# A change to a kernel

A Trainium2 kernel in raw Bass. Each change is traced through the code before it is run; then its result is given, and at the end why.

## The inputs

From the reference program:

~~~python
kernel_name = 'mk_hybrid_d1_jaxref_r8_3d8558'
~~~

The reference program's inputs, by name, type and shape:

~~~text
L0_attn_a_x: float32 [2, 2048, 128]
L0_attn_a_wq: float32 [1, 128, 128]
L0_attn_a_wk: float32 [1, 128, 128]
L0_attn_a_wv: float32 [1, 128, 128]
L0_attn_a_wo: float32 [1, 128, 128]
L0_attn_b_Wq: float32 [128, 1024]
L0_attn_b_Wk: float32 [128, 1024]
L0_attn_b_Wv: float32 [128, 1024]
L0_attn_b_Wf: float32 [128, 1024]
L0_attn_b_Wb: float32 [128, 16]
L0_attn_b_A_log: float32 [16]
L0_attn_b_dt_bias: float32 [1024]
L0_attn_b_Wg: float32 [128, 1024]
L0_attn_b_bg: float32 [1024]
L0_attn_b_Wo: float32 [1024, 128]
L0_attn_b_norm_w: float32 [64]
L0_ffn_W_r: float32 [128, 128]
L0_ffn_W_k: float32 [128, 128]
L0_ffn_W_v: float32 [128, 128]
L0_ffn_mu_r: float32 [128]
L0_ffn_mu_k: float32 [128]
~~~

## The kernel

This version passes the check below. Parts that the changes do not touch are left out, as marked.

~~~python
from contextlib import ExitStack
import numpy as np
import concourse.bass as bass
from concourse import mybir
F32 = mybir.dt.float32
F32R = mybir.dt.float32r
ALU = mybir.AluOpType
ACT = mybir.ActivationFunctionType
AX = mybir.AxisListType
P = 128
B, T, C = 2, 2048, 128
NT = T // P
GT = 4
G = GT * P
NG = T // G
H, D = 16, 64
HD = H * D
NP = H // 2
# ... lines 19 to 24 left out
C_IDENT, C_LAG, C_STRICT, C_NEG, C_TPOS = (k * P for k in range(5))
# ... lines 26 to 43 left out
        self.mhalf = sb(name + "mhalf", [P, tiles])
# ... lines 45 to 51 left out
    def tile(self, g, j):
        return self.X[:, bass.ds(g.b * NT + g.n * self.tiles + j, 1), :]
# ... lines 54 to 86 left out
    def tile(self, g, j):
        return self.X[:, bass.ds(j * NT + g.m, 1), :]
def qkv_phase(nc, io, X, const, qk_hi, qk_lo, V):
    ctx = ExitStack()
    with ctx:
        sb = lambda name, shape, dt=F32: ctx.enter_context(nc.sbuf_tensor("qkv_" + name, shape, dt))
        sem = lambda name: ctx.enter_context(nc.semaphore("qkv_" + name))
# ... lines 94 to 104 left out
        mhalf = sb("mhalf", [P, GT])
# ... lines 106 to 123 left out
        GROUPS = B * NG
# ... lines 125 to 128 left out
        def exists(g):
            return not isinstance(g.m, int) or 0 <= g.m < GROUPS
# ... lines 131 to 232 left out
        def _(eng):
# ... lines 234 to 240 left out
            def copy_x(g):
                eng.wait_ge(xt_full, g.count(1, 1))
                if late(g):
                    eng.wait_ge(v_full, g.count(1, -1))
                    eng.wait_ge(pr_full[3], g.count(1, -1))
                eng.activation(xT[:, g.b, :], xt_ps[g.b][:, :], ACT.Copy).then_inc(xt_copied, 1)
                eng.activation(x_hi[:, g.b, :], xt_ps[g.b][:, :], ACT.Copy).then_inc(xt_copied, 1)
# ... lines 248 to 307 left out
def attention_phase(nc, io, X, const, qk_hi, qk_lo, V, w5_hi, w5_lo, ffn_weights, tables, next_norm):
    ctx = ExitStack()
    with ctx:
        sb = lambda name, shape, dt=F32: ctx.enter_context(nc.sbuf_tensor("at_" + name, shape, dt))
        sem = lambda name: ctx.enter_context(nc.semaphore("at_" + name))
# ... lines 313 to 315 left out
        PARTS = 10
        WIDTH = 5 * HD // (B * PARTS)
# ... lines 318 to 341 left out
        o_full, total_step, o_ready = sem("o_full"), sem("total_step"), sem("o_ready")
# ... lines 343 to 370 left out
        def ring(b, job):
# ... lines 372 to 400 left out
        def _(eng):
# ... lines 402 to 411 left out
            def split_w5(b, k):
                eng.wait_ge(w5_loaded[k % 2], 16 * (b * (PARTS // 2) + k // 2 + 1))
                part = bass.ds((b * PARTS + k) * WIDTH, WIDTH)
# ... lines 415 to 504 left out
        def _(eng):
# ... lines 506 to 531 left out
            def residual(b, n):
                k, before = ring(b, ("wo", n, 0))
                eng.wait_ge(t_full[k], before + 1)
                xt = X[:, bass.ds(b * NT + n, 1), :]
# ... lines 536 to 561 left out
        def _(eng):
            def exponentials(b, n):
# ... lines 564 to 570 left out
                for j in range(blocks(n)):
                    k, width = bank(n, j), min(G, (n + 1) * P - j * G)
                    eng.activation(probs[:, n % 2, j * G:j * G + width], s_ps[:, k * G:k * G + width], ACT.Exp, bias=ntop[:, n % 2, 1:2],
                                   scale=1.0 / C, accum_out=psums[:, n % 2, j:j + 1]).then_inc(exp_ready, 1)
# ... lines 575 to 624 left out
def ffn_phase(nc, X, const, weights, norm, name, out=None, tables=None, next_norm=None):
# ... lines 626 to 628 left out
    with ctx:
        sb = lambda what, shape, dt=F32: ctx.enter_context(nc.sbuf_tensor(name + what, shape, dt))
        sem = lambda what: ctx.enter_context(nc.semaphore(name + what))
# ... lines 632 to 649 left out
        GROUPS = B * NG
# ... lines 651 to 654 left out
        def exists(g):
            return not isinstance(g.m, int) or 0 <= g.m < GROUPS
# ... lines 657 to 716 left out
        def _(eng):
# ... lines 718 to 720 left out
            def copy_x(g):
                eng.wait_ge(xt_full, g.count(1, 1))
                if late(g):
                    eng.wait_ge(k_full, g.count(1, -1))
                    eng.wait_ge(r_full, g.count(1, -1))
                    eng.activation(xT[:, g.b, 0:1], xT[:, g.b, G:G + 1], ACT.Copy).then_inc(carried, 1)
                    eng.wait_ge(carried, g.count(1, -1))
                eng.activation(xT[:, g.b, 1:1 + G], xt_ps[g.b][:, :], ACT.Copy).then_inc(xt_ready, 1)
                eng.wait_ge(xt_ready, g.count(1, 1))
                eng.activation(x_hi[:, g.b, :], xT[:, g.b, :], ACT.Copy).then_inc(hi_ready, 1)
# ... lines 731 to 740 left out
            def slot(g):
# ... lines 742 to 746 left out
                if tables is not None and isinstance(g.m, int):
                    if g.m < 2:
                        tables.scalar_heads(eng, range(g.m * H // 2, (g.m + 1) * H // 2))
                    elif GROUPS - 2 <= g.m < GROUPS:
                        half = g.m - (GROUPS - 2)
# ... lines 752 to 756 left out
        def _(eng):
# ... lines 758 to 782 left out
            def values(g):
# ... lines 784 to 787 left out
                mm.then_inc(o_full, 1)
# ... lines 789 to 796 left out
                    keys(g.later(-1))
            run_slots(eng, slot)
PROJ = [("k", 0), ("k", 1), ("v", 0), ("v", 1), ("q", 0), ("q", 1), ("f", 0), ("f", 1), ("g", 0), ("g", 1)]
# ... lines 800 to 806 stand in the diff
def chunk(c):
    return slice(c * L, (c + 1) * L)
def w5_part(dst, w5, k):
    kind, half = PROJ[k // 2]
    if kind not in "fg":
        return dst, w5[:, k * HALF:(k + 1) * HALF]
    base, odd, part = PROJ.index((kind, 0)) * G, half, k % 2
    src = w5[:, base + part * G:base + (part + 1) * G].rearrange("c (j o d) -> c j o d", j=4, o=2)
    return dst.rearrange("c (j d) -> c j d", j=4), src[:, :, odd, :]
class Ring:
    def __init__(self, jobs, has, steps, banks):
        self.banks = banks
        self.place = {}
        had = [0] * banks
        for m in steps:
            for job in jobs:
                if has(m, job):
                    bank = len(self.place) % banks
                    self.place[m, job] = bank, had[bank]
                    had[bank] += 1
    def turn(self, m, job):
        return self.place[m, job]
class LinearTables:
# ... lines 830 to 835 left out
        self.rates_loaded, self.loaded, self.rate_step, self.rate_ready, self.decay_exp, self.decay_ready, self.w_ready, self.cleared, self.ones_set = (
            sem("lt_" + n) for n in (
            "rates_loaded", "loaded", "rate_step", "rate_ready", "decay_exp", "decay_ready", "w_ready",
            "cleared", "ones_set"))
    def make_room(self, nc, sb):
        with ExitStack() as whole:
            self.w_out = whole.enter_context(nc.sbuf_tensor("lt_w_out", [P, NP, P], F32))
        self.w_out_lo = sb("lt_w_out_lo", [P, NP, P], F32R)
        self.w_out_hi = sb("lt_w_out_hi", [P, NP, P], F32R)
# ... lines 845 to 848 left out
        self.decay = sb("lt_decay", [P, H, L])
        self.decay_q = sb("lt_decay_q", [P, NP, L])
        self.decay_k = sb("lt_decay_k", [P, H])
# ... lines 852 to 857 stand in the diff
        self.state = sb("lt_state", [P, B, NP, D])
    def sync_rates(self, eng):
        src = self.io["a_log"].rearrange("(o n) -> o n", o=1).broadcast_to([P, H])
        eng.dma_start(self.rate[:, :], src).then_inc(self.rates_loaded, 16)
        for half in range(2):
            src = self.io["a_log_pairs"][half:half + 1, :].broadcast_to([D, NP])
            eng.dma_start(self.rate_col[half * D:(half + 1) * D, :], src).then_inc(self.rates_loaded, 16)
    LOADS = 15
    def sync(self, eng):
        io, loaded = self.io, self.loaded
        for half in range(2):
            rows = slice(half * D, (half + 1) * D)
            for odd in range(2):
                chunks = slice(odd * NP // 2, (odd + 1) * NP // 2)
                for row, where in (("dt_bias", self.bias_f), ("bg", self.bias_g)):
                    src = io[row].rearrange("(i h o d) -> d h o i", h=2, o=2, d=D)
                    eng.dma_start(where[rows, chunks], src[:, half, odd, :], allow_slow_non_contiguous=True).then_inc(loaded, 16)
# ... lines 875 to 890 left out
    def scalar_heads(self, eng, heads):
        for h in heads:
            eng.activation(self.decay[:, h, :], self.lag[:, :], ACT.Exp,
                           scale=self.rate[:, h:h + 1]).then_inc(self.decay_exp, 1)
    def scalar_pairs(self, eng, pairs):
        for r in pairs:
            eng.activation(self.decay_q[:, r, :], self.const[:, C_TPOS:C_TPOS + L], ACT.Exp,
                           scale=self.rate_col[:, r:r + 1]).then_inc(self.decay_exp, 1)
    def scalar_rest(self, eng):
        for c, left in enumerate((C_LAG + L, C_LEFT)):
            eng.activation(self.decay_k[chunk(c), :], self.rate[chunk(c), :], ACT.Exp,
                           scale=self.const[chunk(c), left:left + 1]).then_inc(self.decay_exp, 1)
        eng.activation(self.decay_s[:, :], self.rate_col[:, :], ACT.Exp, scale=float(L)).then_inc(self.decay_exp, 1)
    def gpsimd_strict(self, eng):
        eng.wait_ge(self.decay_exp, H)
        strict = self.strict[:, :].unsqueeze(1).broadcast_to([P, H, L])
        eng.tensor_tensor(self.decay[:, :, :], self.decay[:, :, :], strict, ALU.mult).then_inc(self.decay_ready, 1)
    def gpsimd_clear(self, eng):
# ... lines 909 to 919 stand in the diff
                eng.memset(self.pick[rows, r, 2 * low + r:2 * low + r + 1], 1.0).then_inc(self.ones_set, 1)
                eng.memset(self.pick[rows, 2 + r, 2 * r + low:2 * r + low + 1], 1.0).then_inc(self.ones_set, 1)
        eng.wait_ge(self.ones_set, 8)
        for odd in range(2):
            parts = [self.const[0:32, C_IDENT + at:C_IDENT + at + H].rearrange("p (i r) -> p i r", r=4)[:, :, 2 * odd:2 * odd + 2]
                     .unsqueeze(3).broadcast_to([32, 4, 2, D]) for at in (0, H)]
            where = self.spread[0:32, 4 * odd:4 * odd + 4, :].rearrange("p i (h e) -> p i h e", h=2)
            eng.tensor_tensor(where, parts[0], parts[1], ALU.add).then_inc(self.ones_set, 1)
        eng.wait_ge(self.ones_set, 10)
    def vector(self, eng):
        eng.wait_ge(self.loaded, 16 * self.LOADS)
        eng.tensor_scalar(self.w_out[:, :, :], self.w_out[:, :, :], self.norm_w[:, 0:1], 4.0, ALU.mult, ALU.mult).then_inc(self.w_ready, 1)
        eng.tensor_scalar(self.bias_f[:, :], self.bias_f[:, :], -0.5, None, ALU.mult).then_inc(self.w_ready, 1)
        eng.tensor_scalar(self.bias_g[:, :], self.bias_g[:, :], 0.5, None, ALU.mult).then_inc(self.w_ready, 1)
class LastFfn:
# ... lines 935 to 947 left out
    GROUPS = B * NG
# ... lines 949 to 1009 left out
    def copy_x(self, eng, g):
        b = g % 2
        eng.wait_ge(self.xt_full, g + 1)
        if g == 0:
            eng.wait_ge(self.set_up, 1)
        if g >= 2:
            eng.wait_ge(self.k_full, g - 1)
            eng.wait_ge(self.r_full, g - 1)
            eng.activation(self.xT[:, b, 0:1], self.xT[:, b, G:G + 1], ACT.Copy).then_inc(self.carried, 1)
            eng.wait_ge(self.carried, g - 1)
        eng.activation(self.xT[:, b, 1:1 + G], self.banks["xt"][:, :], ACT.Copy).then_inc(self.xt_ready, 1)
        eng.wait_ge(self.xt_ready, g + 1)
        eng.activation(self.x_hi[:, b, :], self.xT[:, b, :], ACT.Copy).then_inc(self.hi_ready, 1)
# ... lines 1023 to 1027 left out
    def square(self, eng, g):
# ... lines 1029 to 1031 left out
        if g >= 2:
            eng.wait_ge(self.o_full, g - 1)
        eng.activation(self.k_act[:, g % 2, :], self.k_pos[:, g % 2, :], ACT.Square).then_inc(self.k_act_ready, 1)
    def clear(self, eng):
        eng.memset(self.xT[:, :, 0:1], 0.0).then_inc(self.set_up, 1)
    def low_part(self, eng, g):
        eng.wait_ge(self.hi_ready, g + 1)
        eng.tensor_tensor(self.x_lo[:, g % 2, :], self.xT[:, g % 2, :], self.x_hi[:, g % 2, :].bitcast(F32), ALU.subtract).then_inc(self.lo_ready, 1)
    def roots(self, eng, g):
        self.norm.inverse_roots(eng, Tile(0, g))
def linear_phase(nc, X, const, w5_hi, w5_lo, tables, norm, next_norm, weights, out):
    ctx = ExitStack()
    with ctx:
        sb = lambda what, shape, dt=F32: ctx.enter_context(nc.sbuf_tensor("la_" + what, shape, dt))
        sem = lambda what: ctx.enter_context(nc.semaphore("la_" + what))
# ... lines 1047 to 1053 stand in the diff
        xT = sb("xT", [P, W])
        x_hi = sb("x_hi", [P, 2, W], F32R)
        x_lo = sb("x_lo", [P, 2, W], F32R)
        qT = sb("qT", [P, NP, W])
        f = sb("f", [P, NP, W])
        kT = sb("kT", [P, B, NP, P])
        qdT = sb("qdT", [P, B, NP, P])
# ... lines 1061 to 1063 left out
        with ExitStack() as before_scaling:
            sq = before_scaling.enter_context(nc.sbuf_tensor("la_sq", [P, NP, W], F32))
            gate = before_scaling.enter_context(nc.sbuf_tensor("la_gate", [P, NP, W], F32))
        u_hi = sb("u_hi", [P, NP, W], F32R)
        u_lo = sb("u_lo", [P, NP, W], F32R)
        sq_k = next_norm.xn[:, :, :].rearrange("p b g -> p (b g)")
        ssk = sb("ssk", [P, B * H])
        beta = sb("beta", [P, B * H])
        coef = sb("coef", [P, B * H])
# ... lines 1073 to 1079 stand in the diff
        ps = [psum(f"ps{r}") for r in range(BANKS)]
        o_ps = [psum(f"o_ps{r}") for r in range(2)]
# ... lines 1082 to 1088 stand in the diff
        k, v = [None, None], [None, None]
        with ExitStack() as keys_and_values:
            for odd in range(2):
                for where, what in ((k, "k"), (v, "v")):
                    where[odd] = keys_and_values.enter_context(nc.sbuf_tensor(f"la_{what}{odd}", [P, B, HD], F32))
        ffn = LastFfn(nc, X, const, weights, next_norm, out,
                      lambda what, shape, dt=F32: ctx.enter_context(nc.sbuf_tensor("f2_" + what, shape, dt)),
                      lambda what: ctx.enter_context(nc.semaphore("f2_" + what)),
                      {"xt": s_ps[1], "k": s_ps[0], "r": o_ps[0], "o": o_ps[1]})
        def exists(m):
            return 0 <= m < NT
        def has(m, job):
            if job == "xt":
                return exists(m + 2)
            if job in ("su", "sT", "sB", "y", "yt") or job[0] == "b" and job != "be":
                return exists(m - 1)
            if job in ("be", "s00", "s01") or job[0] in "kqv":
                return exists(m + 1)
# ... lines 1107 to 1119 stand in the diff
                eng.wait_ge(read[bank], before)
            return bank
        def written(eng, m, job):
            bank, before = ring.turn(m, job)
            eng.wait_ge(full[bank], before + 1)
            return bank
        def taken(eng, m, job):
            bank, before = ring.turn(m, job)
            eng.wait_ge(read[bank], before + 1)
        def tile(b):
            return slice(b * P, (b + 1) * P)
        def part(b, c):
            return slice(b * P + c * L, b * P + (c + 1) * L)
        def by_head(ap):
            return ap.rearrange("p (h d) -> p h d", d=D)
        def over_d(ap):
            return ap.unsqueeze(2).broadcast_to([P, H, D])
        def two(bank):
# ... lines 1138 to 1143 stand in the diff
            def turn_x(n):
                bank = free(eng, n - 2, "xt")
                eng.wait_ge(norm.ready, B * (n + 1))
# ... lines 1147 to 1160 left out
            def by_token(m, job):
                n, b, half = m + 1, int(job[1]) // 2, int(job[1]) % 2
                if job == "k0":
                    eng.wait_ge(s["xlo_ready"], n + 1)
                bank = free(eng, m, job)
                at = (AT_K if job[0] == "k" else AT_V) + half * G
                three(ps[bank][:, :], (x_hi[:, n % 2, tile(b)], x_lo[:, n % 2, tile(b)]),
                      (w5_hi[:, at:at + G], w5_lo[:, at:at + G])).then_inc(full[bank], 1)
# ... lines 1169 to 1176 left out
            def turn_k(m, b):
                for half in range(2):
                    taken(eng, m, f"k{2 * b + half}")
                banks = [free(eng, m, f"kT{2 * b + c}") for c in range(2)]
                for r in range(NP):
                    for c, bank in enumerate(banks):
                        mm = eng.transpose(ps[bank][:, r * L:(r + 1) * L], k[(m + 1) % 2][chunk(c), b, r * P:(r + 1) * P], ident[chunk(c), chunk(c)])
                        if r == NP - 1:
                            mm.then_inc(full[bank], 1)
# ... lines 1186 to 1198 left out
            def attend(m, b, turn):
                if turn == 0:
                    eng.wait_ge(s["vb_ready"], B * m + b + 1)
                    if m > 0 or b > 0:
                        eng.wait_ge(s["u_ready"], 2 * (B * m + b))
                    for odd in range(2):
                        taken(eng, scored(m, b), f"s{b}{odd}")
                else:
                    eng.wait_ge(s["attended"], 2 * (B * m + b) + 1)
                for i in range(4):
                    for h in (4 * i, 4 * i + 1, 4 * i + 2, 4 * i + 3):
                        rows, own = place_of(h)[1], (turn + h) % 2
                        mm = eng.matmul(o_ps[h % 2][rows, part(i, own)], v[m % 2][chunk(own), b, h * D:(h + 1) * D], pT[chunk(own), h, :],
                                        start=(i == 0 and turn == 0), stop=False, skip_group_check=True)
                mm.then_inc(s["attended"], 1)
# ... lines 1214 to 1220 stand in the diff
                    eng.wait_ge(up_read[0], B * m + b + 1)
                for i in range(4):
                    for h in (4 * i, 4 * i + 3, 4 * i + 2, 4 * i + 1):
                        rows, own = place_of(h)[1], slice(h % 2 * D, (h % 2 + 1) * D)
                        mm = eng.matmul(o_ps[h % 2][rows, part(i, c)], state[own, b, h // 2, :], qdT[own, b, h // 2, chunk(c)],
                                        start=False, stop=True, skip_group_check=True)
                mm.then_inc(s["o_full" if c else "recalled"], 1)
            def update(*which):
# ... lines 1229 to 1233 left out
                for h in range(H):
                    rows, cols = slice((h % 2) * D, (h % 2 + 1) * D), slice(h * D, (h + 1) * D)
                    for m, b, c in which:
                        mm = eng.matmul(s_ps[c][rows, (h // 2) * D:(h // 2 + 1) * D], k[m % 2][chunk(c), b, cols], v[m % 2][chunk(c), b, cols],
                                        start=True, stop=True)
                        if h == H - 1:
                            mm.then_inc(up_full[c], 1)
            def sum_squares(m, job):
                bank = free(eng, m, job)
                if job == "sq":
                    if m == 0:
                        eng.wait_ge(tables.ones_set, 10)
                    eng.wait_ge(s["qsq_ready"], 2 * (m + 1))
                else:
                    eng.wait_ge(s["usq_ready"], B * m)
                for r in range(2):
# ... lines 1250 to 1256 stand in the diff
                bank = free(eng, m, "sT")
                for b in range(B):
# ... lines 1259 to 1265 stand in the diff
                mm.then_inc(full[bank], 1)
            def spread_scales(m, j):
                if j == 0:
                    taken(eng, m, "sB")
                bank = free(eng, m, f"b{j}")
                for r in range(2):
                    mm = eng.matmul(ps[bank][:, r * W:(r + 1) * W], spread[:, 2 * j + r, :], scT[:, :], start=True, stop=True)
                mm.then_inc(full[bank], 1)
            def project_out(m):
                if m == 1:
                    eng.wait_ge(s["w_lo_ready"], 1)
# ... lines 1277 to 1290 left out
            def step(m):
                prv, now, nxt = exists(m - 1), exists(m), exists(m + 1)
# ... lines 1293 to 1303 left out
                if nxt:
# ... lines 1305 to 1308 left out
                    by_token(m, "v1")
                if now:
                    attend(m, 0, 0)
                if nxt:
                    turn_k(m, 0)
# ... lines 1314 to 1319 stand in the diff
                if now and nxt:
                    update((m, 0, 1), (m, 1, 0))
                elif now:
# ... lines 1323 to 1338 stand in the diff
                if nxt:
                    by_token(m, "v2")
                    by_token(m, "v3")
# ... lines 1342 to 1345 left out
                if now:
                    by_feature(m, "g0")
                    by_feature(m, "g1")
                if prv:
# ... lines 1350 to 1365 stand in the diff
                    ffn.turn(eng, 1)
                if now:
                    recall(m, 1, 1)
                if now and nxt:
# ... lines 1370 to 1379 left out
            eng.wait_ge(s["u_ready"], 2 * B * NT)
# ... lines 1381 to 1407 left out
        def _(eng):
            def decayed(m, b):
                if m > 0 or b > 0:
                    eng.wait_ge(s["attended"], 2 * (B * m + b))
                for odd in range(2):
# ... lines 1413 to 1426 stand in the diff
            def add_totals(m):
                taken(eng, m - 1, "sq")
                bank = written(eng, m, "su")
                eng.tensor_tensor(total[:, :], ps[bank][:, 0:W], ssq[:, :], ALU.add).then_inc(read[bank], 1)
            def gather_totals(m):
# ... lines 1432 to 1443 stand in the diff
                part = u[:, 2 * j:2 * j + 2, :]
                eng.tensor_tensor(part, two(bank), part, ALU.mult).then_inc(read[bank], 1)
            def low_u(m, j):
                eng.wait_ge(s["uhi_ready"], 4 * (m - 1) + j + 1)
                part = slice(2 * j, 2 * j + 2)
                eng.tensor_tensor(u_lo[:, part, :], u[:, part, :], u_hi[:, part, :].bitcast(F32), ALU.subtract).then_inc(s["ulo_ready"], 1)
            def sum_k(n, b):
                eng.wait_ge(s["ksq_ready"], B * n + b + 1)
                if b == 0 and n > 0:
                    eng.wait_ge(s["coef_step"], 3 * n)
                eng.tensor_reduce(ssk[:, b * H:(b + 1) * H], by_head(sq_k), AX.X, ALU.add).then_inc(s["ksq_summed"], 1)
            def guard_k(n):
                eng.wait_ge(s["ksq_summed"], B * (n + 1))
                eng.tensor_scalar(ssk[:, :], ssk[:, :], L2_EPS ** 2, 4.0, ALU.max, ALU.mult).then_inc(s["ssk_ready"], 1)
            def gate_o(m, b):
                eng.wait_ge(s["o_full"], B * m + b + 1)
# ... lines 1460 to 1462 left out
                for odd in range(2):
                    part = slice(odd * NP // 2, (odd + 1) * NP // 2)
# ... lines 1465 to 1471 left out
            def new_state(m, b, c):
                eng.wait_ge(up_full[c], B * m + b + 1)
                if c == 0:
                    eng.wait_ge(s["recalled"], B * m + b + 1)
                eng.wait_ge(s["faded_second" if c else "faded_first"], B * m + b + 1)
                eng.tensor_tensor(state[:, b, :, :], s_ps[c][:, :].rearrange("p (r e) -> p r e", r=NP), faded[:, b, :, :],
                                  ALU.add).then_inc(up_read[c], 1)
            def residual(m):
# ... lines 1480 to 1482 left out
                eng.tensor_tensor(xs, ys, xs, ALU.add).then_inc(read[bank], 1)
            def normalize(n):
                written(eng, n - 4, "xt")
                norm.normalize(eng, Tile(0, n))
            def split_w_out():
# ... lines 1488 to 1504 stand in the diff
                    ffn.moments(eng, 2)
                    ffn.moments(eng, 3)
                if now:
                    new_state(m, 0, 0)
                    decayed(m, 1)
# ... lines 1510 to 1531 stand in the diff
                if now:
                    gate_o(m, 0)
                if m >= -1 and exists(m + 3):
# ... lines 1535 to 1538 left out
                if prv:
                    residual(m)
                if m == LAST:
                    ffn.normalize(eng, 2)
# ... lines 1543 to 1550 stand in the diff
                step(m)
            gate_u(LAST, 0)
            add_totals(NT)
# ... lines 1554 to 1560 stand in the diff
            scale_u(NT, 2)
            low_u(NT, 1)
            scale_u(NT, 3)
            low_u(NT, 2)
# ... lines 1565 to 1582 left out
        @block.scalar
        def _(eng):
            def silu_token(m, job):
# ... lines 1586 to 1599 stand in the diff
            def gates(m, kind, j):
                where, bias = (f, bias_f) if kind == "f" else (gate, bias_g)
                if j == 0 and m > 0:
                    if kind == "f":
                        eng.wait_ge(s["u_ready"], 2 * B * m)
                    else:
                        eng.wait_ge(s["ug_ready"], B * m)
                        written(eng, m, "y")
                bank = written(eng, m, f"{kind}{j}")
                for r in range(2):
                    c = 2 * j + r
                    act = eng.activation(where[:, c, :], ps[bank][:, r * W:(r + 1) * W], ACT.Tanh, bias=bias[:, c:c + 1], scale=0.5)
# ... lines 1612 to 1617 stand in the diff
                eng.wait_ge(tables.w_ready, 1)
                eng.activation(tables.w_out_hi[:, :, :], tables.w_out[:, :, :], ACT.Copy).then_inc(s["w_hi_ready"], 1)
            def copy_kT(m, j):
                b, c = j // 2, j % 2
                bank = written(eng, m, f"kT{j}")
                eng.activation(kT[:, b, :, chunk(c)], ps[bank][:, :].rearrange("p (r t) -> p r t", r=NP), ACT.Copy).then_inc(read[bank], 1)
# ... lines 1624 to 1629 left out
            def copy_x(n):
                if n > 0:
                    eng.wait_ge(s["xlo_ready"], n)
                    written(eng, n - 2, "be")
                bank = written(eng, n - 2, "xt")
                eng.activation(xT[:, :], ps[bank][:, 0:W], ACT.Copy).then_inc(s["xt_ready"], 1)
                eng.activation(x_hi[:, n % 2, :], ps[bank][:, 0:W], ACT.Copy).then_inc(read[bank], 1)
            def beta_tanh(n):
                if n > 0:
                    eng.wait_ge(s["coef_step"], 3 * n)
                bank = written(eng, n - 1, "be")
                eng.activation(beta[:, :], ps[bank][:, 0:B * H], ACT.Tanh, scale=0.5).then_inc(read[bank], 1)
            def square_k(n, b):
                taken(eng, n - 1, f"k{2 * b + 1}")
# ... lines 1644 to 1653 stand in the diff
                if prv:
                    square_u(m - 1, 1)
                if now:
                    for j in range(4):
                        gates(m, "f", j)
                if nxt:
# ... lines 1660 to 1675 stand in the diff
                if nxt:
                    silu_token(m, "v2")
                if prv:
                    high_u(m, 2)
# ... lines 1680 to 1704 stand in the diff
                step(m)
            square_u(LAST, 1)
            ffn.square(eng, 0)
            ffn.copy_x(eng, 2)
# ... lines 1709 to 1727 left out
        def _(eng):
# ... lines 1729 to 1734 left out
            def coefficients(n):
                taken(eng, n - 1, "be")
                eng.tensor_tensor(beta[:, :], beta[:, :], ones[:, :], ALU.add).then_inc(s["coef_step"], 1)
# ... lines 1738 to 1740 left out
                eng.tensor_tensor(coef[:, :], ssk[:, :], mhalf[:, :], ALU.pow).then_inc(s["coef_step"], 1)
                eng.wait_ge(s["coef_step"], 3 * n + 2)
                eng.tensor_tensor(coef[:, :], coef[:, :], beta[:, :], ALU.mult).then_inc(s["coef_step"], 1)
            def weigh_v(n, b):
# ... lines 1745 to 1747 left out
                own = by_head(v[n % 2][:, b, :])
                eng.tensor_tensor(own, own, over_d(coef[:, b * H:(b + 1) * H]), ALU.mult).then_inc(s["vb_ready"], 1)
            def decay_keys(n, b):
                eng.wait_ge(s["ksq_ready"], B * n + b + 1)
                for half in range(2):
# ... lines 1753 to 1765 stand in the diff
                elif m > 0:
                    eng.wait_ge(up_read[1], B * (m - 1) + b + 1)
                over_e = decay_s[:, :].unsqueeze(2).broadcast_to([P, NP, D])
# ... lines 1769 to 1798 stand in the diff
                    weigh_v(m + 1, 1)
                if now and nxt:
                    fade(m, 1, 1)
                if exists(m + 2):
                    low_x(m + 2)
                if m == LAST - 2:
# ... lines 1805 to 1811 stand in the diff
            step(STEPS[0])
            tables.gpsimd_clear(eng)
            tables.gpsimd_selectors(eng)
            for m in STEPS[1:-1]:
# ... lines 1816 to 1829 left out
def build(nc, io, out):
    ctx = ExitStack()
    with ctx:
        sb = lambda name, shape, dt=F32: ctx.enter_context(nc.sbuf_tensor(name, shape, dt))
        X = sb("X", [P, B * NT, C])
# ... lines 1835 to 1837 left out
        sem = lambda name: ctx.enter_context(nc.semaphore(name))
        weights = FfnWeights(io, sb, sem)
        tables = LinearTables(io, const, sb, sem)
# ... lines 1841 to 1852 left out
def constants():
# ... lines 1854 to 1862 left out
    half = C // 2
# ... lines 1864 to 1867 left out
def kernel(**inputs):
# ... lines 1869 to 1896 left out
    io = {n: nc.dram_tensor("in_" + n, v.shape, mybir.dt.from_np(v.dtype), kind="ExternalInput").ap() for n, v in arrays.items()}
# ... lines 1898 to 1901 left out
~~~

## The check

Each version is built for the chip and then run in the instruction-level simulator with its race detector on. The run must end, and the outputs must be finite and agree with the reference within bounds. A version can fail by a data race, a semaphore race, a deadlock, NaN or inf, wrong values, a read of memory that it has not written, or a refusal by the build. The simulator fills memory that was never written with NaN and refuses most reads of bytes that still belong to an earlier tile.

## Change 1, to the kernel above

~~~diff
--- before.py
+++ after.py
@@ -800,7 +800,6 @@
 W = B * P
 HALF = G // 2
 L = P // 2
-ROOT_STEPS = 3
 AT_K, AT_V, AT_Q, AT_F, AT_G = (k * HD for k in range(5))
 def place_of(h):
     return (h % 2) * (NP // 2) + h // 4, slice((h // 2) % 2 * D, ((h // 2) % 2 + 1) * D)
@@ -852,6 +851,7 @@
         self.decay_s = sb("lt_decay_s", [P, NP])
         self.mhalf = sb("lt_mhalf", [P, B * H])
         self.ones = sb("lt_ones", [P, B * H])
+        self.zeros = sb("lt_zeros", [P, B, H])
         self.pick = sb("lt_pick", [P, 4, 32])
         self.spread = sb("lt_spread", [P, NP, P], F32R)
         self.parts = sb("lt_parts", [P, B, P], F32R)
@@ -909,11 +909,12 @@
         eng.memset(self.pick[:, :, :], 0.0).then_inc(self.cleared, 1)
         eng.memset(self.parts[:, :, :].bitcast(F32), 0.0).then_inc(self.cleared, 1)
         eng.memset(self.spread[:, :, :].bitcast(F32), 0.0).then_inc(self.cleared, 1)
+        eng.memset(self.zeros[:, :, :], 0.0).then_inc(self.cleared, 1)
         eng.memset(self.mhalf[:, :], -0.5).then_inc(self.cleared, 1)
         eng.memset(self.ones[:, :], 1.0).then_inc(self.cleared, 1)
         eng.memset(self.state[:, :, :, :], 0.0).then_inc(self.cleared, 1)
     def gpsimd_selectors(self, eng):
-        eng.wait_ge(self.cleared, 6)
+        eng.wait_ge(self.cleared, 7)
         for r in range(2):
             for low in range(2):
                 rows = slice(low * D, (low + 1) * D)
@@ -1047,7 +1048,7 @@
         psum = lambda what: ctx.enter_context(nc.psum_tensor("la_" + what, [P, G], F32))
         w_beta, bias_f, bias_g = tables.w_beta, tables.bias_f, tables.bias_g
         decay, decay_q, decay_k, decay_s = tables.decay, tables.decay_q, tables.decay_k, tables.decay_s
-        mhalf, ones, pick, spread = tables.mhalf, tables.ones, tables.pick, tables.spread
+        mhalf, ones, zeros, pick, spread = tables.mhalf, tables.ones, tables.zeros, tables.pick, tables.spread
         parts, state = tables.parts, tables.state
         ident = const[:, C_IDENT:C_IDENT + P]
         xn = norm.xn
@@ -1073,7 +1074,6 @@
         ssq = sb("ssq", [P, W])
         total = sb("total", [P, W])
         scale = sb("scale", [P, B, H])
-        root = sb("root", [P, B, H])
         scT = sb("scT", [P, W], F32R)
         yT = sb("yT", [P, W])
         BANKS = 4
@@ -1082,7 +1082,7 @@
         s_ps = [psum(f"s_ps{c}") for c in range(2)]
         full, read = bank_sems(sem, "full", BANKS), bank_sems(sem, "read", BANKS)
         names = ("xt_ready xlo_ready beta_ready qsq_ready ksq_ready usq_ready ksq_summed ssk_ready coef_step vb_ready kd_ready "
-                 "qd_ready faded_first faded_second o_full u_ready ug_ready scale_step attended recalled w_hi_ready w_lo_ready "
+                 "qd_first qd_second faded_first faded_second o_full u_ready ug_ready scale_step attended recalled w_hi_ready w_lo_ready "
                  "uhi_ready ulo_ready").split()
         s = {n: sem(n) for n in names}
         up_full, up_read = bank_sems(sem, "up_full", 2), bank_sems(sem, "up_read", 2)
@@ -1107,13 +1107,10 @@
             return exists(m)
         STEPS = range(-2, NT + 1)
         LAST = NT - 1
-        ring = Ring(("f0 f1 su f2 sT f3 be k0 k1 v0 v1 kT0 kT1 s10 s11 sq sB k2 b0 b1 k3 b2 b3 v2 v3 q0 q1 q2 q3 y g0 g1 yt g2 g3 xt "
-                     "kT2 kT3 s00 s01").split(), has, STEPS, BANKS)
+        ring = Ring(("f0 f1 su f2 sT f3 be k0 k1 v0 v1 kT0 kT1 k2 k3 s10 s11 sq sB b0 b1 b2 b3 v2 v3 q0 q1 q2 q3 y g0 g1 yt g2 "
+                     "kT2 kT3 g3 xt s00 s01").split(), has, STEPS, BANKS)
         def scored(m, b):
             return m - 1 if b == 0 else m
-        def squares(m, c):
-            own = (k if c < NP // 2 else v)[(m + 1) % 2][:, 1, :].rearrange("p (c t) -> p c t", c=NP // 2)
-            return own[:, c % (NP // 2), :]
         def free(eng, m, job):
             bank, before = ring.turn(m, job)
             if before:
@@ -1138,6 +1135,13 @@
             return ps[bank][:, :].rearrange("p (r t) -> p r t", r=2)
         def four(where):
             return where[:, :].rearrange("p (r t) -> p r t", r=4)
+        def decay_queries(eng, m, b):
+            taken(eng, m - 1, "q3")
+            if m > 0:
+                eng.wait_ge(s["o_full"], B * (m - 1) + b + 1)
+            by_chunk = lambda ap: ap.rearrange("p r (c t) -> p r c t", c=2)
+            eng.tensor_tensor(by_chunk(qdT[:, b, :, :]), by_chunk(qT[:, :, tile(b)]),
+                              decay_q[:, :, :].unsqueeze(2).broadcast_to([P, NP, 2, L]), ALU.mult).then_inc(s["qd_second" if b else "qd_first"], 1)
         block = ctx.enter_context(nc.Block())
         @block.tensor
         def _(eng):
@@ -1214,7 +1218,7 @@
             def recall(m, b, c):
                 if c == 0:
                     eng.wait_ge(s["attended"], 2 * (B * m + b + 1))
-                    eng.wait_ge(s["qd_ready"], B * m + b + 1)
+                    eng.wait_ge(s["qd_second" if b else "qd_first"], m + 1)
                     if m > 0:
                         eng.wait_ge(up_read[1], B * (m - 1) + b + 1)
                 else:
@@ -1250,7 +1254,7 @@
                     for quad in range(4):
                         chunk = 2 * quad + r if job == "sq" else 4 * r + quad
                         mm = eng.matmul(ps[bank][32 * quad:32 * (quad + 1), 0:W], pick[:, r if job == "sq" else 2 + r, :],
-                                        squares(m, chunk) if job == "sq" else sq[:, chunk, :], start=(r == 0), stop=(r == 1))
+                                        sq[:, chunk, :], start=(r == 0), stop=(r == 1))
                 mm.then_inc(full[bank], 1)
             def turn_totals(m):
                 taken(eng, m, "su")
@@ -1259,7 +1263,7 @@
                     mm = eng.transpose(ps[bank][:, tile(b)], total[:, tile(b)], ident)
                 mm.then_inc(full[bank], 1)
             def turn_scales(m):
-                eng.wait_ge(s["scale_step"], ROOT_STEPS * m)
+                eng.wait_ge(s["scale_step"], 3 * m)
                 bank = free(eng, m, "sB")
                 for b in range(B):
                     mm = eng.transpose(ps[bank][:, tile(b)], parts[:, b, :].bitcast(F32), ident)
@@ -1314,6 +1318,10 @@
                 if now:
                     attend(m, 0, 1)
                     recall(m, 0, 0)
+                if nxt:
+                    by_token(m, "k2")
+                    by_token(m, "k3")
+                if now:
                     scores(m, 1)
                     sum_squares(m, "sq")
                     recall(m, 0, 1)
@@ -1323,16 +1331,8 @@
                     update((m, 1, 0))
                 if prv:
                     turn_scales(m)
-                if nxt:
-                    by_token(m, "k2")
-                if prv:
-                    spread_scales(m, 0)
-                    spread_scales(m, 1)
-                if nxt:
-                    by_token(m, "k3")
-                if prv:
-                    spread_scales(m, 2)
-                    spread_scales(m, 3)
+                    for j in range(4):
+                        spread_scales(m, j)
                 if m == LAST:
                     eng.wait_ge(up_read[1], B * LAST)
                     ffn.turn(eng, 0)
@@ -1350,16 +1350,15 @@
                     turn_y(m)
                 if now:
                     by_feature(m, "g2")
+                    attend(m, 1, 0)
+                if nxt:
+                    turn_k(m, 1)
+                if now:
+                    attend(m, 1, 1)
+                    recall(m, 1, 0)
                     by_feature(m, "g3")
                 if exists(m + 2):
                     turn_x(m + 2)
-                if now:
-                    attend(m, 1, 0)
-                if nxt:
-                    turn_k(m, 1)
-                if now:
-                    attend(m, 1, 1)
-                    recall(m, 1, 0)
                 if nxt:
                     scores(m + 1, 0)
                 if m == LAST:
@@ -1413,14 +1412,6 @@
                     bank = written(eng, scored(m, b), f"s{b}{odd}")
                     eng.tensor_tensor(pT[:, odd::2, :], ps[bank][:, :].rearrange("p (r t) -> p r t", r=NP), decay[:, odd::2, :],
                                       ALU.mult).then_inc(read[bank], 1)
-            def square_q(m):
-                taken(eng, m - 1, "q3")
-                if m > 0:
-                    eng.wait_ge(up_full[1], B * m)
-                for half, where in enumerate((k, v)):
-                    part = qT[:, half * NP // 2:(half + 1) * NP // 2, :]
-                    own = where[(m + 1) % 2][:, 1, :].rearrange("p (c t) -> p c t", c=NP // 2)
-                    eng.tensor_tensor(own, part, part, ALU.mult).then_inc(s["qsq_ready"], 1)
             def guard_q(m):
                 bank = written(eng, m, "sq")
                 eng.tensor_scalar(ssq[:, :], ps[bank][:, 0:W], L2_EPS ** 2, 256 * RMS_EPS, ALU.max, ALU.mult).then_inc(read[bank], 1)
@@ -1432,12 +1423,6 @@
                 bank = written(eng, m, "sT")
                 rows = ps[bank][:, 0:W].rearrange("p (q r) -> p q r", r=32)
                 eng.tensor_copy(scale[:, :, :].rearrange("p b (j r) -> p (b j) r", r=4), rows[:, :, 0:4]).then_inc(read[bank], 1)
-            def split_scales(m):
-                eng.wait_ge(s["scale_step"], ROOT_STEPS * (m - 1) + 1)
-                high = parts[:, :, 0:H]
-                eng.tensor_copy(high, root[:, :, :]).then_inc(s["scale_step"], 1)
-                eng.wait_ge(s["scale_step"], ROOT_STEPS * (m - 1) + 2)
-                eng.tensor_tensor(parts[:, :, H:2 * H], root[:, :, :], high.bitcast(F32), ALU.subtract).then_inc(s["scale_step"], 1)
             def scale_u(m, j):
                 eng.wait_ge(s["ug_ready"], B * m)
                 bank = written(eng, m, f"b{j}")
@@ -1488,17 +1473,23 @@
                 eng.wait_ge(s["w_hi_ready"], 1)
                 eng.tensor_tensor(tables.w_out_lo[:, :, :], tables.w_out[:, :, :], tables.w_out_hi[:, :, :].bitcast(F32),
                                   ALU.subtract).then_inc(s["w_lo_ready"], 1)
+            def split_w_out():
+                eng.wait_ge(s["w_hi_ready"], 1)
+                eng.tensor_tensor(tables.w_out_lo[:, :, :], tables.w_out[:, :, :], tables.w_out_hi[:, :, :].bitcast(F32),
+                                  ALU.subtract).then_inc(s["w_lo_ready"], 1)
             def step(m):
                 prv, now, nxt = exists(m - 1), exists(m), exists(m + 1)
                 if now:
                     decayed(m, 0)
+                if prv and now:
+                    new_state(m - 1, 1, 1)
                 if prv:
+                    add_totals(m)
+                    gather_totals(m)
                     gate_u(m - 1, 0)
-                    add_totals(m)
                     gate_u(m - 1, 1)
-                    gather_totals(m)
-                if now:
-                    square_q(m)
+                if now:
+                    decay_queries(eng, m, 1)
                 if now and exists(m + 2):
                     normalize(m + 2)
                 if m == LAST:
@@ -1510,22 +1501,15 @@
                     guard_q(m)
                 if nxt:
                     sum_k(m + 1, 0)
-                if prv:
-                    split_scales(m)
+                    sum_k(m + 1, 1)
+                    guard_k(m + 1)
                 if now and nxt:
                     new_state(m, 0, 1)
                 if prv:
-                    scale_u(m, 0)
-                    scale_u(m, 1)
-                    low_u(m, 0)
-                    scale_u(m, 2)
-                    low_u(m, 1)
-                    scale_u(m, 3)
-                    low_u(m, 2)
-                    low_u(m, 3)
-                if nxt:
-                    sum_k(m + 1, 1)
-                    guard_k(m + 1)
+                    for j in range(4):
+                        scale_u(m, j)
+                    for j in range(4):
+                        low_u(m, j)
                 if m == LAST - 1:
                     ffn.normalize(eng, 0)
                     ffn.normalize(eng, 1)
@@ -1543,8 +1527,6 @@
                 if now:
                     new_state(m, 1, 0)
                     gate_o(m, 1)
-                if now and nxt:
-                    new_state(m, 1, 1)
                 if m == -1:
                     split_w_out()
             for m in STEPS[:-1]:
@@ -1554,7 +1536,6 @@
             gate_u(LAST, 1)
             gather_totals(NT)
             ffn.normalize(eng, 3)
-            split_scales(NT)
             scale_u(NT, 0)
             scale_u(NT, 1)
             low_u(NT, 0)
@@ -1586,14 +1567,13 @@
                 n, b, half = m + 1, int(job[1]) // 2, int(job[1]) % 2
                 if exists(m - 1):
                     eng.wait_ge(up_full[1], B * (m - 1) + b + 1)
-                if exists(m) and b == 1:
-                    written(eng, m, "sq")
                 bank = written(eng, m, job)
                 where = k if job[0] == "k" else v
                 eng.activation(where[n % 2][:, b, half * G:(half + 1) * G], ps[bank][:, :], ACT.Silu).then_inc(read[bank], 1)
             def silu_q(m, j):
                 if j == 0 and exists(m):
-                    eng.wait_ge(s["qd_ready"], B * (m + 1))
+                    eng.wait_ge(s["qd_first"], m + 1)
+                    eng.wait_ge(s["qd_second"], m + 1)
                     eng.wait_ge(s["qsq_ready"], 2 * (m + 1))
                 bank = written(eng, m, f"q{j}")
                 eng.activation(qT[:, 2 * j:2 * j + 2, :], two(bank), ACT.Silu).then_inc(read[bank], 1)
@@ -1612,6 +1592,8 @@
                 act.then_inc(read[bank], 1)
             def high_u(m, j):
                 taken(eng, m, f"b{j}")
+                if j == 0 and exists(m):
+                    written(eng, m, "sq")
                 part = slice(2 * j, 2 * j + 2)
                 eng.activation(u_hi[:, part, :], u[:, part, :], ACT.Copy).then_inc(s["uhi_ready"], 1)
             def high_w_out():
@@ -1644,10 +1626,17 @@
                 if n > 0 or b > 0:
                     eng.wait_ge(s["ksq_summed"], B * n + b)
                 eng.activation(sq_k, k[n % 2][:, b, :], ACT.Square).then_inc(s["ksq_ready"], 1)
+            def square_q(m, half):
+                if half == 0 and m > 0:
+                    written(eng, m, "su")
+                part = slice(half * NP // 2, (half + 1) * NP // 2)
+                eng.activation(sq[:, part, :], qT[:, part, :], ACT.Square).then_inc(s["qsq_ready"], 1)
             def square_u(m, b):
                 eng.wait_ge(s["u_ready"], 2 * (B * m + b + 1))
                 if b == 0 and m > 0:
                     written(eng, m, "y")
+                elif b == 0:
+                    written(eng, m, "sq")
                 eng.activation(sq[:, :, tile(b)], u[:, :, tile(b)], ACT.Square).then_inc(s["usq_ready"], 1)
             def step(m):
                 prv, now, nxt = exists(m - 1), exists(m), exists(m + 1)
@@ -1660,16 +1649,23 @@
                     beta_tanh(m + 1)
                     silu_token(m, "k0")
                     silu_token(m, "k1")
+                if now:
+                    square_q(m, 0)
+                if nxt:
                     silu_token(m, "v0")
                     silu_token(m, "v1")
-                    square_k(m + 1, 0)
                     copy_kT(m, 0)
                     copy_kT(m, 1)
+                if now:
+                    square_q(m, 1)
+                if nxt:
+                    silu_token(m, "k2")
+                    silu_token(m, "k3")
+                    square_k(m + 1, 0)
                 if prv:
                     copy_scales(m)
                 if nxt:
-                    silu_token(m, "k2")
-                    silu_token(m, "k3")
+                    square_k(m + 1, 1)
                 if prv:
                     high_u(m, 0)
                     high_u(m, 1)
@@ -1680,25 +1676,25 @@
                     high_u(m, 3)
                 if nxt:
                     silu_token(m, "v3")
-                    square_k(m + 1, 1)
                     for j in range(4):
                         silu_q(m, j)
                 if m == -1:
                     high_w_out()
                 if m == LAST:
-                    written(eng, m, "sq")
                     ffn.copy_x(eng, 0)
                 if prv:
                     copy_y(m)
                 if now:
                     square_u(m, 0)
-                    for j in range(4):
+                    for j in range(3):
                         gates(m, "g", j)
-                if exists(m + 2):
-                    copy_x(m + 2)
                 if nxt:
                     copy_kT(m, 2)
                     copy_kT(m, 3)
+                if now:
+                    gates(m, "g", 3)
+                if exists(m + 2):
+                    copy_x(m + 2)
                 if m == LAST:
                     ffn.copy_x(eng, 1)
             for m in STEPS[:-1]:
@@ -1753,13 +1749,6 @@
                     written(eng, n - 1, f"kT{2 * b + half}")
                 own = by_head(k[n % 2][:, b, :])
                 eng.tensor_tensor(own, own, over_d(decay_k[:, :]), ALU.mult).then_inc(s["kd_ready"], 1)
-            def decay_queries(m, b):
-                taken(eng, m - 1, "q3")
-                if m > 0:
-                    eng.wait_ge(s["o_full"], B * (m - 1) + b + 1)
-                by_chunk = lambda ap: ap.rearrange("p r (c t) -> p r c t", c=2)
-                eng.tensor_tensor(by_chunk(qdT[:, b, :, :]), by_chunk(qT[:, :, tile(b)]),
-                                  decay_q[:, :, :].unsqueeze(2).broadcast_to([P, NP, 2, L]), ALU.mult).then_inc(s["qd_ready"], 1)
             def fade(m, b, c):
                 if c > 0:
                     eng.wait_ge(up_read[0], B * m + b + 1)
@@ -1769,30 +1758,32 @@
                 eng.tensor_tensor(faded[:, b, :, :], state[:, b, :, :], over_e, ALU.mult).then_inc(s["faded_second" if c else "faded_first"], 1)
             def invert_totals(m):
                 taken(eng, m, "sT")
-                if m > 1:
-                    eng.wait_ge(s["scale_step"], ROOT_STEPS * (m - 1))
                 powers = mhalf[:, :].rearrange("p (b h) -> p b h", b=B)
-                eng.tensor_tensor(root[:, :, :], scale[:, :, :], powers, ALU.pow).then_inc(s["scale_step"], 1)
+                eng.tensor_tensor(scale[:, :, :], scale[:, :, :], powers, ALU.pow).then_inc(s["scale_step"], 1)
+                eng.wait_ge(s["scale_step"], 3 * m - 2)
+                high = parts[:, :, 0:H]
+                eng.tensor_tensor(high, scale[:, :, :], zeros[:, :, :], ALU.add).then_inc(s["scale_step"], 1)
+                eng.wait_ge(s["scale_step"], 3 * m - 1)
+                eng.tensor_tensor(parts[:, :, H:2 * H], scale[:, :, :], high.bitcast(F32), ALU.subtract).then_inc(s["scale_step"], 1)
             def step(m):
                 prv, now, nxt = exists(m - 1), exists(m), exists(m + 1)
                 if now:
-                    decay_queries(m, 0)
-                    decay_keys(m, 1)
+                    decay_queries(eng, m, 0)
                 if now and exists(m + 2):
                     norm.inverse_roots(eng, Tile(0, m + 2))
                 if prv:
                     invert_totals(m)
                 if now:
+                    decay_keys(m, 1)
+                if now and nxt:
+                    fade(m, 0, 1)
+                if now:
                     fade(m, 1, 0)
-                    decay_queries(m, 1)
                 if m == LAST:
                     ffn.roots(eng, 2)
                     ffn.roots(eng, 3)
                 if nxt:
                     decay_keys(m + 1, 0)
-                if now and nxt:
-                    fade(m, 0, 1)
-                if nxt:
                     fade(m + 1, 0, 0)
                     coefficients(m + 1)
                     weigh_v(m + 1, 0)
@@ -1805,7 +1796,6 @@
                     next_norm.first_gpsimd(eng)
                 if m == LAST:
                     eng.wait_ge(up_full[1], B * LAST)
-                    written(eng, m, "sq")
                     ffn.clear(eng)
                     ffn.low_part(eng, 0)
                     ffn.low_part(eng, 1)
~~~

### Trace

1. Hunks in order.
- `ROOT_STEPS` goes.
- `zeros` [P,B,H] is added and cleared, and the selectors wait `cleared` at 7.
- `root` goes, and `qd_ready` splits into `qd_first` and `qd_second`.
- The ring moves k2/k3, b0..b3, kT2/kT3, g3 and xt.
- `squares` goes; `decay_queries` becomes shared by two engines.
- Tensor: the recall wait changes, "sq" reads `sq`, `turn_scales` waits `3 * m`, and the step is reordered.
- Vector: `square_q` and `split_scales` go, `split_w_out` is defined a second time, `new_state(m-1,1,1)` moves to the next step's start, and the step is reordered.
- Scalar: `square_q` writes `sq`, with waits added in `high_u` and `square_u` and "sq" waits dropped.
- GpSimd: `invert_totals` does three ops on `scale`, and the step is reordered.

2. Names and space. `root` loses 2*16*4 = 128 bytes and `zeros` gains 128. The clears are pick, parts, spread, zeros, mhalf, ones, state: 7, equal to the new wait. GpSimd writes `zeros` and is also its only reader. The second `split_w_out` has the same body and simply rebinds the name. One semaphore is added; the full total cannot be formed.

3. Does tensor issue order equal the ring order? Middle step after f3: be k0 k1 v0 v1, attend, kT0 kT1, attend/recall, k2 k3, s10 s11, sq, recall/update, sB, b0 b1 b2 b3, v2 v3, q's and y (unprinted lines), g0 g1, yt, g2, attend, kT2 kT3, attend/recall, g3, xt, s00 s01. The ring string reads the same. That is 40 jobs over 4 banks, so a middle step starts on the same bank each time. At m=-1 the absent jobs are skipped by `has` as the `if`s skip them. Closed.

4. Scalar take order: f's, be, k0 k1, v0 v1, kT0 kT1, k2 k3, sB, v2 v3, q's, y, g0..g2, kT2 kT3, g3, xt. It follows the tensor order.

5. Can `square_q` overwrite live bytes? `sq` is in `before_scaling`, released before `u_hi` is allocated, so `u_hi` lies over `sq` and `u_lo` over `gate`. Sequence in step m: `square_u(m-1,1)` fills `sq`, the "su" matmuls read it, and `square_q(m,0)` does `written(eng, m, "su")` first. Then "sq" reads it, after `qsq_ready` 2(m+1). `high_u(m,0)` has `written(eng, m, "sq")` before writing `u_hi`. `square_u(m,0)` waits for y(m). At m=0 no su exists and nothing earlier wrote `sq`; `square_u(0,0)` takes the `elif` and waits for sq(0). At NT `exists(m)` is false and no q squares exist. Closed for every trip.

6. `square_q` reads `qT`, written on the same engine by `silu_q(m-1, j)`. Is completion ordered? `silu_q` increments `read[bank]`; tensor's `free` for the job four places later waits for it. In a middle step yt reuses q3's bank, and scalar then waits for g2, issued later. At m=-1 the jobs after q3 are kT2 kT3 xt s00 s01; s00 reuses q3's bank and scalar waits for f0 of step 0 after it. Ordered. The next overwrite of `qT` waits `qsq_ready`, `qd_first`, `qd_second`, and q0's bank; q0 comes after `scores(m,1)` on tensor, and the Trainium skill says matmuls start and complete in program order.

7. Is the split of `qd_ready` consistent? `decay_queries(eng, m, 0)` on GpSimd adds one to `qd_first` per m, and the vector call adds one to `qd_second`. Both recall and `silu_q` wait m+1. At m=0 each is 1. Had one counter stayed, two engines would have fed it unordered; with two, each has one source. The operands are SBUF with three free dims [NP,2,L], and the Trainium skill gives VectorE's tensor_tensor three 3-D patterns. `qdT[:,1]` was last read by `recall(m-1,1,1)`; `o_full` at 2(m-1)+2 covers it.

8. `scale` in place. First trip m=1: pow gives 1, wait 1, high gives 2, wait 2, low gives 3; tensor waits 3. m=2: waits 4 and 5, ends at 6. m=16: ends at 48, tensor waits 48. Can vector's `gather_totals(m+1)` overwrite `scale` while the low part of m reads it? `scale_u(m, j)` ran earlier on vector and needs b{j}, which follows sB, which waited `3 * m`. Ordered. Can GpSimd overwrite `parts` while sB(m-1) reads it? `taken(eng, m, "sT")` follows tensor's sT(m), issued after sB(m-1). Ordered. The high part goes through an F32R output before the subtraction, so the split still holds; the first `parts` clear is under `cleared`.

9. `new_state(m-1,1,1)` at the next step's start. Its `up_full[1]` 2(m-1)+2 comes from the update closing step m-1, and `fade(m-1,1,1)` is earlier on GpSimd. Among the waiters at 2m are `fade(m,1,0)` and `recall(m,1,0)`, both later. Total for `up_read[1]`: 15 of (m,0,1) plus 15 of (m,1,1) = 30 = `B * LAST`. At LAST `prv and now` holds, so the 30th increment occurs.

10. Deadlock on the middle trip? Vector early: sT needs su added and f0 taken, neither on `gate_u`. `new_state(m,0,0)` needs `recall(m,0,0)`, which needs `decay_queries(m,0)`, first on GpSimd. `decayed(m,1)` needs s10/s11, whose banks wait for kT0/kT1 taken by scalar. sq's bank waits for k2 taken, and scalar's k2 follows `square_q(m,1)`. `guard_q` and `sum_k(m+1,0)` proceed. `sum_k(m+1,1)` waits for `square_k(m+1,1)`, behind `copy_scales`, behind sB. sB needs k3 taken, `invert_totals(m)`, `recall(m,0,1)` (after `new_state(m,0,0)`) and the update, whose printed producer `decay_keys(m,1)` follows `invert_totals`. None needs `new_state(m,0,1)` of this step. b3 needs sB taken, which is before `square_k`. No cycle.

11. Second half. `attend(m,1,0)` now precedes g3 and waits for `gate_o(m,0)`. Vector reaches it after `low_u`, fed by `high_u(m,3)`, which lies before scalar's g jobs. kT2 and kT3 need g0 and g1 taken; `gates` needs `ug_ready` and y. g3 needs yt taken by `residual`, before `new_state(m,1,0)`. Clear. The waits inside `gate_o` and `update` are partly left out.

12. `copy_x(m+2)` writes `x_hi[:, m % 2]`, which g3 reads: xt still follows g3 on tensor and scalar waits for xt. `copy_kT(m,2)` overwrites `kT[:,1]` after `turn_k(m,1)`, itself after `scores(m,1)`. Closed.

13. Removed "sq" waits at LAST. The FFN buffers lie over k and v; old squares used the even buffers there, new ones do not. GpSimd waits `up_full[1]` 30 before `ffn.clear`; scalar's first copy waits `set_up`. `silu_token` for b=1 waits `up_full[1]` at 2(m-1)+2, so the old tile's readers are done. `ffn.normalize(0)` at LAST-1 overwrites `xn`, the home of `sq_k`, after both `sum_k` on vector, and scalar's last square was awaited.

14. Nothing found fails. The riskiest new access is `square_q` and `high_u` sharing the bytes of `sq`/`u_hi`; `written(eng, m, "su")` and `written(eng, m, "sq")` close it. What remains open is in unprinted waits, which the change does not touch. The forecast is a pass.

Verdict before the run: it passes the check (chance of passing: 87 in 100).

### Result

The version passed the check. It also gave the right result on a Trainium2 chip.

## Why change 1 passed

A near version deadlocked:

~~~text
DeadlockException: Deadlock detected!
simulate(): machine quiescent with 49 timeline(s) still parked — deadlock:
  core 0 I-13034: parked on SemWait { wait: SyncWait { sync_type: semaphore, id: 176, ant_name: Some("n2_rstd_step"), wait_mode: sem_ge_imm, wait_value: Some(6), wait_reg: None }, receive_overhead_ns: 7 }
  core 0 I-14648: parked on SemWait { wait: SyncWait { sync_type: semaphore, id: 212, ant_name: Some("la_ksq_summed"), wait_mode: sem_ge_imm, wait_value: Some(3), wait_reg: None }, receive_overhead_ns: 8 }
[cut]
~~~

From that version to this one:

~~~diff
--- before.py
+++ after.py
@@ -1770,4 +1770,6 @@
                 if now:
                     decay_queries(eng, m, 0)
+                if now and exists(m + 2):
+                    norm.inverse_roots(eng, Tile(0, m + 2))
                 if prv:
                     invert_totals(m)
@@ -1778,6 +1780,4 @@
                 if now:
                     fade(m, 1, 0)
-                if now and exists(m + 2):
-                    norm.inverse_roots(eng, Tile(0, m + 2))
                 if m == LAST:
                     ffn.roots(eng, 2)
~~~

The easiest break is the order in GpSimd's `step`. Change 1 moves `fade(m, 0, 1)` far forward, and `norm.inverse_roots(eng, Tile(0, m + 2))` must stay ahead of it. `fade` with c=1 waits `up_read[0]` at `B * m + b + 1`, which vector's `new_state(m, 0, 0)` raises. Vector issues that after `normalize(m + 2)`, which needs the roots of the same tile. With the roots placed before `invert_totals(m)`, vector gets through `normalize` and reaches `new_state`.

The near version puts the roots after both fades. At m=0 GpSimd's `fade(0, 0, 1)` needs `up_read[0]` at 1, vector needs the roots of tile 2, and each stands in front of what the other needs. The message fits: a wait on `n2_rstd_step` at 6 is likely vector's `normalize(2)` (the body of the `norm.normalize` it calls is not printed). The wait on `la_ksq_summed` at 3 is scalar's `square_k(1, 1)`, since 2*1+1 = 3; it needs `sum_k(1, 0)`, which vector issues after `normalize(2)`. The rule comes from the code: two in-order streams must not each wait for an item behind the other's wait.

The trace in hindsight. The forecast was right. Step 10, the deadlock walk, decided it, but it traced `new_state(m, 0, 0)` only to `recall(m, 0, 0)` and "`decay_queries(m,0)`, first on GpSimd". It left out vector's earlier `normalize(m + 2)`, GpSimd's `inverse_roots`, and the wait of `fade(m, 0, 1)` on `up_read[0]`, the one place where a near version hangs. "No cycle" was true, with that loop untested. The recounts hold: 40 ring jobs, 7 clears, 48 scale steps, 30 increments of `up_read[1]`. Step 5's overlay of `u_hi` on `sq` infers the allocator's placement. Steps 9 and 11 lean on partly unprinted `update` and `gate_o` lines. The pass settles those doubts for this program in the simulator, and the chip run gave the right result.

To carry over. When a reorder moves a cross-engine wait forward in one in-order stream, list everything that stream issues after the wait, and check that the engine which must satisfy it needs none of those items first; here that means roots before `fade(m, 0, 1)`, because `normalize` precedes `new_state`.
